# A change to a kernel

A Trainium2 kernel in raw Bass. Each change is traced through the code before it is run; then its result is given, and at the end why.

## The inputs

The reference program's inputs, by name, type and shape:

~~~text
x: float32 [64, 32, 512]
itok_B_0_7: int32 [64]
itok_B_2182_4065: int32 [64]
_lenS: int32 [64]
L0_cond_W_sess: float32 [8, 32, 64]
L0_cond_b_sess: float32 [8, 64]
L0_cond_W2: float32 [64, 32]
L0_cond_b2: float32 [32]
L0_ffn_A: float32 [4, 16, 512]
L0_ffn_B: float32 [4, 512, 16]
L0_ffn_Wr: float32 [4, 512]
L1_cond_W: float32 [512, 512]
L1_cond_Wr: float32 [8, 512]
L1_cond_A: float32 [8, 16, 512]
L1_cond_B: float32 [8, 512, 16]
L1_ffn_W_base: float32 [512, 512]
L1_ffn_b_base: float32 [512]
L1_ffn_enc0: float32 [32, 512]
L1_ffn_enc1: float32 [8, 512]
L1_ffn_coefs0: float32 [3, 512, 32]
L1_ffn_coefs1: float32 [3, 512, 8]
L1_ffn_mask0: bool [3, 512, 32]
L1_ffn_mask1: bool [3, 512, 8]
~~~

## The kernel

This version passes the check below. Parts that the changes do not touch are left out, as marked.

~~~python
from contextlib import ExitStack
import numpy as np
import concourse.bass as bass
from concourse import mybir
class Tile:
    def __init__(self, n, c, ring, total):
        self.n, self.c, self.ring, self.total = n, c, ring, total
        self.slot = c % ring
    def __add__(self, d):
        return Tile(self.n, self.c + d, self.ring, self.total)
    def __sub__(self, d):
        return self + (-d)
    @property
    def real(self):
        return self.n is not None or 0 <= self.c < self.total
    def count(self, per_tile=1, more=0):
        if self.n is None:
            return per_tile * self.c + more
        return self.n * (per_tile * self.ring) + (per_tile * self.c + more)
    def round(self, per_round, more=0):
        if self.n is None:
            return per_round * (self.c // self.ring) + more
        return self.n * per_round + (per_round * (self.c // self.ring) + more)
    def after(self, d):
        return self.n is not None or self.c >= d
def run_tiles(eng, ring, total, first, last, body, head=None):
    head = head or 2 * ring - 1
    rounds = (total - 2 - head) // ring
    stop = head + rounds * ring
    for c in range(first, head):
        body(Tile(None, c, ring, total))
    with eng.Fori(0, rounds) as n:
        for c in range(head, head + ring):
            body(Tile(n, c, ring, total))
    for c in range(stop, last + 1):
        body(Tile(None, c, ring, total))
def adaln_ffn(nc, x, session_ids, seq_lens, channel_counts, W_sess, b_sess, W2, b2, A0, B0, Wr0,
# ... lines 38 to 40 left out
    ALU = mybir.AluOpType
    ACT = mybir.ActivationFunctionType
    X = mybir.AxisListType.X
    ds = bass.ds
    NB, C, T = x.shape
    S, _, H = W_sess.shape
    P = 128
    QB = P // C
    NT = NB // QB
    NC = T // P
    E0, R = A0.shape[0], A0.shape[1]
    E1 = A1.shape[0]
    D = T
    K0, K1 = E0 * R, E1 * R
    NM = K0 + E0
    R0, R1 = enc0.shape[0], enc1.shape[0]
    RE = R0 + R1
    NE = coefs0.shape[0]
    L1C = K1 + E1
    NX = L1C + D
    HX = NX // 2
    OA = HX - L1C
    LANG_BIAS, SCALE0, SCALE1, NEG = 5.0, 4.0, 2.0, -3.0e38
    WARM_UP, KEEP_UP = 12, 6
    HP = P // 2
# ... lines 66 to 69 left out
    with ctx:
        def sb(name, shape, dt=fp32):
            return ctx.enter_context(nc.sbuf_tensor(name, shape, dt))
        def sem(name):
            return ctx.enter_context(nc.semaphore(name))
        bank = [ctx.enter_context(nc.psum_tensor(f"bank{k}", [P, 512], fp32)) for k in range(8)]
# ... lines 76 to 110 left out
        enc = sb("enc", [P, D])
        coef = sb("coef", [P, NE * NC, RE])
        mask = sb("mask", [P, NE * NC, RE], u8)
        wsum = sb("wsum", [P, NC, P])
        g_t = sb("g_t", [P, D])
        w_h, w_l = (select[:, k * NB:(k + 1) * NB, :].rearrange("p b c -> p (b c)").rearrange("p (k n) -> p k n", k=NC)
                    for k in range(2))
        wb_h = sb("wb_h", [P, NC, D], f32r)
# ... lines 119 to 121 left out
        b0_t = sb("b0_t", [P, E0 * NC, R])
        b0_h = sb("b0_h", [P, NC, 2, K0], f32r)
        b0_l = sb("b0_l", [P, NC, 2, K0], f32r)
        b1_h = sb("b1_h", [P, NC, K1], f32r)
        b1_l = sb("b1_l", [P, NC, K1], f32r)
        mxh = sb("mxh", [P, NC, NX], f32r)
        mxl = sb("mxl", [P, NC, NX], f32r)
        bmh = sb("bmh", [P, NX], f32r)
        bml = sb("bml", [P, NX], f32r)
        m2h = sb("m2h", [P, D], f32r)
        m2l = sb("m2l", [P, D], f32r)
        bias_b = sb("bias_b", [P, D])
        xn = sb("xn", [P, 2, 2, T])
        xg = [sb(f"xg{k}", [P, 2, T], f32r) for k in range(2)]
        wg_up = [sb(f"wg_up{k}", [P, 2, QB // 2, H], f32r) for k in range(2)]
        wg_low = [sb(f"wg_low{k}", [P, QB // 2, H], f32r) for k in range(2)]
        hact = sb("hact", [P, 2, 2, T])
        ysum = sb("ysum", [P, 2, NC, QB, C])
        y0 = sb("y0", [P, 2, NC, QB, C])
        mid = sb("mid", [P, NT, NM])
        r0 = [sb(f"r0_{k}", [P, NT, E0]) for k in range(7)]
        s0 = [sb(f"s0_{k}", [P, NT]) for k in range(8)]
        gates0 = sb("gates0", [P, NT, E0])
        lang = sb("lang", [P, NT, E1])
        xs = dft_sb
        xth = [sb(f"xth{k}", [P, NC, P], f32r) for k in range(3)]
        xtl = [sb(f"xtl{k}", [P, NC, P], f32r) for k in range(3)]
        gm = sb("gm", [P, 3, 2, K0])
        gmt = [sb(f"gmt{k}", [P, P], f32r) for k in range(3)]
        gh = sb("gh", [P, 3, K1])
        ght_h = [sb(f"ght_h{k}", [P, P], f32r) for k in range(3)]
        ght_l = [sb(f"ght_l{k}", [P, P], f32r) for k in range(3)]
        r1 = [sb(f"r1_{k}", [P, E1]) for k in range(8)]
        s1 = [sb(f"s1_{k}", [P, 1]) for k in range(9)]
        o_sb = wbase_nat
        ids_in, lens_in, sess_in, bsess_in, w2_in, b2_in = map(sem, ("ids_in", "lens_in", "sess_in", "bsess_in", "w2_in", "b2_in"))
        routers_in, coef_in, dft_in, enc_in = map(sem, ("routers_in", "coef_in", "dft_in", "enc_in"))
        wbase_in, w_in, a1_in, b1_in, b0_in, bias_in = map(sem, ("wbase_in", "w_in", "a1_in", "b1_in", "b0_in", "bias_in"))
# ... lines 160 to 167 left out
        routersT_saved, wsum_step = sem("routersT_saved"), sem("wsum_step")
        w_h_ready, w_split, b1_split = sem("w_h_ready"), sem("w_split"), sem("b1_split")
        b0_split = [sem(f"b0_split{k}") for k in range(2)]
        wbh_saved = sem("wbh_saved")
        x1_in = [sem(f"x1_in{k}") for k in range(2)]
        xh_ready, xl_ready, wb_ready = sem("xh_ready"), sem("xl_ready"), sem("wb_ready")
        a_done, h_ready = sem("a_done"), sem("h_ready")
        y_done, ysum_ready, y0_ready = sem("y_done"), sem("ysum_ready"), sem("y0_ready")
        mid_done, mid_saved = sem("mid_done"), sem("mid_saved")
        g_done, g_saved, wb_done, wb_saved = sem("g_done"), sem("g_saved"), sem("wb_done"), sem("wb_saved")
        a1t_done, a1h_ready, a1l_ready, wr1_split = sem("a1t_done"), sem("a1h_ready"), sem("a1l_ready"), sem("wr1_split")
        m1_done, mx_ready, mxh_ready, mxl_ready = sem("m1_done"), sem("mx_ready"), sem("mxh_ready"), sem("mxl_ready")
        m2_done, m2h_ready, m2l_ready = sem("m2_done"), sem("m2h_ready"), sem("m2l_ready")
# ... lines 181 to 186 left out
        gh_ready, ght_done, ghth_ready, ghtl_ready = sem("gh_ready"), sem("ght_done"), sem("ghth_ready"), sem("ghtl_ready")
        out_done, out_saved, half_saved, gate1 = sem("out_done"), sem("out_saved"), sem("half_saved"), sem("gate1")
        stored = [sem(f"stored{k}") for k in range(3)]
        bank_a, bank_y, bank_mid = bank[0:2], bank[2:4], bank[4]
        slots = [(bank[0], bank[1]), (bank[2], bank[3]), (bank[4], bank[5])]
        bank_g, bank_x = bank[6], bank[7]
        bank_bm = bank[5], bank[3]
        bank_wb = bank[4:8]
        bank_small, bank_g_t, bank_a1 = bank[2], bank[3], bank[5]
        psum_hbias = bank_small[:, 0:NB]
        psum_routers = bank_small[:, NB:NB + NC * (NM + E1)].rearrange("p (k n) -> p k n", k=NC)
        def select_part(engine, k):
            n = NB // 2
            return engine.tensor_tensor(
                select[:, k * n:(k + 1) * n, :],
                id_sel[:, :, :].rearrange("p j b -> p (j b)")[:, k * n:(k + 1) * n].unsqueeze(2).to_broadcast([P, n, C]),
                delta[:, :].unsqueeze(1).to_broadcast([P, n, C]), ALU.mult)
        block = ctx.enter_context(nc.Block())
        @block.sync
        def _(sp):
            def load(t):
                if not t.real:
                    return
                if t.after(2):
                    sp.wait_ge(xl_ready, t.count(2, -2))
                for half in range(2):
                    sp.dma_start(xn[half * HP:(half + 1) * HP, t.slot, :, :],
                                 x_groups[:, ds(t.count(), 1), :, :].squeeze(1)).then_inc(x1_in[t.slot], 16)
            def double_w(first, last, doubled):
                for j in range(2):
                    here, there = slice(j * HP, (j + 1) * HP), slice((1 - j) * HP, (2 - j) * HP)
                    sp.dma_start(w_up[there, first:last, j, :], w_up[here, first:last, j, :]).then_inc(doubled, 16)
            sp.dma_start(id_b[:, :], session_ids.partition_broadcast(P)).then_inc(ids_in, 16)
            sp.dma_start(cc_b[:, :], channel_counts.partition_broadcast(P)).then_inc(ids_in, 16)
            sp.dma_start(w_sess[:, :, :], W_sess.rearrange("(j s) c h -> (s c) j h", j=2)).then_inc(sess_in, 16)
            load(Tile(None, 0, 2, NT))
            sp.dma_start(b_sess2[:, :, :], b_sess.unsqueeze(1).to_broadcast([S, 2, H])).then_inc(bsess_in, 16)
            sp.dma_start(routers[0:K0, :], A0.rearrange("e r t -> (e r) t")).then_inc(routers_in, 16)
            sp.dma_start(routers[K0:NM, :], Wr0).then_inc(routers_in, 16)
# ... lines 226 to 228 left out
            sp.wait_ge(zeroed, 8 + QB)
            sp.dma_start(w2_blk[0:H, 0:C], W2).then_inc(w2_in, 16)
            sp.dma_start(w2_blk[H:2 * H, C:2 * C], W2).then_inc(w2_in, 16)
            sp.dma_start(enc[0:R0, :], enc0).then_inc(enc_in, 16)
            sp.dma_start(enc[R0:RE, :], enc1).then_inc(enc_in, 16)
            sp.wait_ge(wsel_saved, 3)
            double_w(0, 4, first_doubled)
            load(Tile(None, 1, 2, NT))
            sp.wait_ge(wsel_saved, 12)
            double_w(4, NT, rest_doubled)
            load(Tile(None, 2, 2, NT))
            load(Tile(None, 3, 2, NT))
            load(Tile(None, 4, 2, NT))
            sp.dma_start(a1_nat[:, :], A1.rearrange("e r d -> (e r) d")).then_inc(a1_in, 16)
            for k in range(2):
                sp.dma_start(w_nat[:, k * NC // 2:(k + 1) * NC // 2, :],
                             W.rearrange("(k p) n -> p k n", p=P)[:, k * NC // 2:(k + 1) * NC // 2, :]).then_inc(w_in, 16)
                load(Tile(None, 5 + k, 2, NT))
            sp.dma_start(b1_t[:, :, :], B1.rearrange("e (k p) r -> p (e k) r", p=P)).then_inc(b1_in, 16)
            load(Tile(None, 7, 2, NT))
            sp.dma_start(b0_t[:, :, :], B0.rearrange("e (k p) r -> p (e k) r", p=P)).then_inc(b0_in, 16)
            sp.dma_start(bias_b[:, :], b_base.partition_broadcast(P)).then_inc(bias_in, 16)
            run_tiles(sp, 2, NT, 8, NT - 1, load, head=8)
            sp.wait_ge(g_done, 1)
            def load2(t):
                if not t.real:
                    return
                if t.after(3):
                    sp.wait_ge(xt_done, t.count(1, -2))
                sp.dma_start(xs[:, t.slot, :], x_tiles[:, ds(t.count(), 1), :].squeeze(1)).then_inc(x2_in[t.slot], 16)
            def store(t):
                if not t.real:
                    return
                sp.wait_ge(half_saved, t.count(1, 1))
                if t.n is None and t.c == NT - 1:
                    sp.dma_start(out_tiles[:, t.c, 0:OA], o_sb[:, t.slot, 0:OA]).then_inc(stored[t.slot], 16)
                    sp.wait_ge(out_saved, NT)
                    sp.dma_start(out_tiles[:, t.c, OA:D], o_sb[:, t.slot, OA:D]).then_inc(stored[t.slot], 16)
                    return
                sp.wait_ge(out_saved, t.count(1, 1))
                sp.dma_start(out_tiles[:, ds(t.count(), 1), :].squeeze(1), o_sb[:, t.slot, :]).then_inc(stored[t.slot], 16)
            def step(t):
                load2(t + 2)
                store(t - 2)
# ... lines 273 to 276 left out
        def _(pool):
# ... lines 278 to 308 left out
            def spread_w(t):
                if not t.real:
                    return
                if t.after(2):
                    pool.wait_ge(a_done, t.count(2, -2))
                if t.n is None and t.c == 0:
                    pool.wait_ge(pair_ready, 1)
                    pool.wait_ge(wsel_saved, 3)
                    pool.wait_ge(first_doubled, 32)
                if t.n is None and t.c == 3:
                    pool.wait_ge(wsel_saved, 12)
                    pool.wait_ge(rest_doubled, 32)
                up = [P, 2, QB // 2, H]
                g.tensor_tensor(wg_up[t.slot][:, :, :, :], w_up[:, ds(t.count(), 1), :, :].squeeze(1).unsqueeze(2).to_broadcast(up),
                                pair[:, :].unsqueeze(1).unsqueeze(3).to_broadcast(up), ALU.mult).then_inc(wb_ready, 1)
                low = [P, QB // 2, H]
                g.tensor_tensor(wg_low[t.slot][:, :, :], w_low[:, ds(t.count(), 1), :].to_broadcast(low),
                                pair[:, :].unsqueeze(2).to_broadcast(low), ALU.mult).then_inc(wb_ready, 1)
            def mask_y(t):
                if not t.real:
                    return
                pool.wait_ge(ysum_ready, t.count(1, 1))
                if t.after(2):
                    pool.wait_ge(mid_done, t.count(1, -1))
                g.tensor_tensor(y0[:, t.slot, :, :, :], ysum[:, t.slot, :, :, :],
                                t_mask[:, :, ds(t.count(QB), QB)].unsqueeze(3).to_broadcast([P, NC, QB, C]),
                                ALU.mult).then_inc(y0_ready, 1)
            def step(t):
                spread_w(t + 1)
                mask_y(t - 1)
            run_tiles(pool, 2, NT, -1, NT + 1, step)
            def gate_l0(t):
                if not t.real:
                    return
                if t.after(3):
                    pool.wait_ge(gmt_done, t.count(1, -2))
                shape = [P, 2, E0, R]
                g.tensor_tensor(gm[:, t.slot, :, :].rearrange("p a (e r) -> p a e r", e=E0),
                                mid[:, ds(t.count(), 1), 0:K0].rearrange("p a (e r) -> p a e r", e=E0).to_broadcast(shape),
                                gates0[:, ds(t.count(), 1), :].unsqueeze(3).to_broadcast(shape),
                                ALU.mult).then_inc(gm_ready, 1)
# ... lines 350 to 352 left out
        def _(act):
            a = nc.scalar
            act.wait_ge(consts, 5)
            a.activation(table[:, 0:1], p_col[:, :], ACT.Gelu).then_inc(table_used, 1)
            act.dma_start(wbase_nat[:, :, :], W_base.rearrange("(k p) n -> p k n", p=P)).then_inc(wbase_in, 16)
            for dst, src in ((coef, (coefs0, coefs1)), (mask, (mask0, mask1))):
                act.dma_start(dst[:, :, 0:R0], src[0].rearrange("e (k p) r -> p (e k) r", p=P)).then_inc(coef_in, 16)
                act.dma_start(dst[:, :, R0:RE], src[1].rearrange("e (k p) r -> p (e k) r", p=P)).then_inc(coef_in, 16)
            act.dma_start(dft_sb[:, :, :], dft.rearrange("(k p) n -> p k n", p=P)).then_inc(dft_in, 16)
            def split_x(t):
                act.wait_ge(x1_in[t.slot], t.round(32, 32))
                a.activation(xg[t.slot][:, :, :], xn[:, t.slot, :, :], ACT.Copy).then_inc(xh_ready, 1)
            def gelu(t):
                if (t + 2).real and not t.real:
                    split_x(t + 2)
                if not t.real:
                    return
                for j in range(2):
                    act.wait_ge(a_done, t.count(2, j + 1))
                    if t.after(2) and j == 0:
                        act.wait_ge(y_done, t.count(1, -1))
                    a.activation(hact[:, t.slot, j, :], bank_a[j][:, :], ACT.Gelu,
                                 bias=h_bias[:, ds(t.count(2, j), 1)]).then_inc(h_ready, 1)
                if (t + 2).real:
                    split_x(t + 2)
            def save_wsel(k):
                act.wait_ge(wsel_done, k + 1)
                four = slice(k * 4, (k + 1) * 4)
                gathered = bank[k][:, :].rearrange("p (g a h) -> p g a h", g=4, a=2)
                for j in range(2):
                    half = slice(j * HP, (j + 1) * HP)
                    a.activation(w_up[half, four, j, :], gathered[half, :, 0, :], ACT.Copy).then_inc(wsel_saved, 1)
                a.activation(w_low[:, four, :], gathered[:, :, 1, :], ACT.Copy).then_inc(wsel_saved, 1)
            split_x(Tile(None, 0, 2, NT))
            save_wsel(0)
            save_wsel(1)
            save_wsel(2)
            save_wsel(3)
            split_x(Tile(None, 1, 2, NT))
            act.wait_ge(small_done, 1)
            for k in range(2):
                a.activation(h_bias[k * H:(k + 1) * H, :], psum_hbias[k * H:(k + 1) * H, k:NB:2],
                             ACT.Copy).then_inc(hbias_saved, 1)
            act.wait_ge(hbias_saved, 2)
            act.wait_ge(g_done, 1)
            a.activation(g_t[:, :], bank_g_t[:, :], ACT.Copy).then_inc(g_saved, 1)
            gelu(Tile(None, 0, 2, NT))
            for m in range(NC):
                act.wait_ge(wb_done, m + 1)
                a.activation(wb_h[:, m, :], bank_wb[m][:, :], ACT.Copy).then_inc(wbh_saved, 1)
            gelu(Tile(None, 1, 2, NT))
            def gelu_and_w(t):
                gelu(t)
                if t.n is None and t.c >= NT - 2:
                    act.wait_ge(w_in, 32)
                    for k in range(2 * (t.c - NT + 2), 2 * (t.c - NT + 3)):
                        a.activation(w_h[:, k, :], w_nat[:, k, :], ACT.Copy).then_inc(w_h_ready, 1)
            run_tiles(act, 2, NT, 2, NT - 1, gelu_and_w)
            a.activation(table[:, 1:2], p_col[:, :], ACT.Sigmoid).then_inc(table_used, 1)
            act.wait_ge(a1t_done, 1)
            a.activation(mxh[:, :, 0:K1], bank_a1[:, :].rearrange("p (k n) -> p k n", k=NC), ACT.Copy).then_inc(a1h_ready, 1)
# ... lines 414 to 421 left out
            def step(t):
                u = t + 1
                if u.real:
                    act.wait_ge(xt_done, u.count(1, 1))
                    if u.after(3):
                        act.wait_ge(x_done, u.count(1, -2))
                    a.activation(xth[u.slot][:, :, :], bank_x[:, :].rearrange("p (k n) -> p k n", k=NC),
                                 ACT.Copy).then_inc(xth_ready, 1)
                u = t + 1
                if u.real:
                    act.wait_ge(gmt_done, u.count(1, 1))
                    a.activation(gmt[u.slot][:, :], bank_g[:, P:2 * P], ACT.Copy).then_inc(gmth_ready, 1)
                u = t - 1
                if u.real:
                    act.wait_ge(gap1_ready, u.count(1, 1))
                    a.activation(s1[5][:, :], s1[2][:, :], ACT.Sigmoid, scale=-1.0).then_inc(exp1_ready, 1)
                    a.activation(s1[6][:, :], s1[2][:, :], ACT.Sigmoid).then_inc(exp1_ready, 1)
                u = t - 1
                if u.real:
                    act.wait_ge(ght_done, u.count(1, 1))
                    if u.after(3):
                        act.wait_ge(out_done, u.count(2, -4))
                    a.activation(ght_h[u.slot][:, :], bank_g[:, 0:P], ACT.Copy).then_inc(ghth_ready, 1)
# ... lines 445 to 450 left out
        def _(dve):
# ... lines 452 to 482 left out
            def step(t):
                u = t + 1
                if u.real:
                    dve.wait_ge(xh_ready, u.count(1, 1))
                    for j in range(2):
                        low = slice((1 - j) * HP, (2 - j) * HP)
                        v.tensor_tensor(xg[u.slot][low, j, :], xn[low, u.slot, j, :], xg[u.slot][low, j, :].bitcast(fp32),
                                        ALU.subtract).then_inc(xl_ready, 1)
                u = t - 1
                if u.real:
                    dve.wait_ge(y_done, u.count(1, 1))
                    if u.after(2):
                        dve.wait_ge(y0_ready, u.count(1, -1))
                    v.tensor_tensor(ysum[:, u.slot, :, :, :].rearrange("p k b c -> p (k b) c"),
                                    bank_y[u.slot][:, :].rearrange("p (n c) -> p n c", c=C),
                                    b2_b[:, :].unsqueeze(1).to_broadcast([P, NC * QB, C]), ALU.add).then_inc(ysum_ready, 1)
                u = t - 2
                if u.real:
                    dve.wait_ge(mid_done, u.count(1, 1))
                    v.tensor_copy(mid[:, ds(u.count(), 1), :].squeeze(1), bank_mid[:, 0:NM]).then_inc(mid_saved, 1)
            step(Tile(None, -1, 2, NT))
            dve.wait_ge(coef_in, 64)
            v.tensor_tensor(coef[:, :, :], coef[:, :, :], mask[:, :, :], ALU.mult).then_inc(wsum_step, 1)
            dve.wait_ge(wsum_step, 1)
            dve.wait_ge(zeroed, 8 + QB)
            v.tensor_tensor(wsum[:, :, 0:RE], coef[:, 0:NC, :], coef[:, NC:2 * NC, :], ALU.add).then_inc(wsum_step, 1)
            for e in range(2, NE):
                dve.wait_ge(wsum_step, e)
                v.tensor_tensor(wsum[:, :, 0:RE], wsum[:, :, 0:RE], coef[:, e * NC:(e + 1) * NC, :], ALU.add).then_inc(wsum_step, 1)
            step(Tile(None, 0, 2, NT))
            dve.wait_ge(hbias_saved, 2)
            v.tensor_copy(routersT[:, :, :], psum_routers).then_inc(routersT_saved, 1)
            dve.wait_ge(lens_in, 16)
            for k in range(NC):
                v.tensor_scalar(t_mask[:, k, :], sl_b[:, :], t_col[:, k:k + 1], None, ALU.is_gt).then_inc(prep, 1)
            dve.wait_ge(b2_in, 16)
            step(Tile(None, 1, 2, NT))
            def wb_low(m):
                dve.wait_ge(wbh_saved, m + 1)
                v.tensor_tensor(wb_l[:, m, :], bank_wb[m][:, :], wb_h[:, m, :].bitcast(fp32), ALU.subtract).then_inc(wb_saved, 1)
            wb_low(0)
            def split_scaled(parts, src, scale, s):
                src = src[:, :, :].rearrange("p (e k) r -> p k e r", k=NC)
                high, low = (part.rearrange("p k (e r) -> p k e r", r=R) for part in parts)
                v.tensor_scalar(high, src, scale, None, ALU.mult).then_inc(s, 1)
                dve.wait_ge(s, 1)
                for k in range(NC):
                    v.scalar_tensor_tensor(low[:, k], src[:, k], scale, high[:, k].bitcast(fp32), ALU.mult,
                                           ALU.subtract).then_inc(s, 1)
            def step_and_weights(t):
                step(t)
                if t.n is None and 2 <= t.c < NC + 1:
                    wb_low(t.c - 1)
                if t.n is None and t.c in (NT - 2, NT - 1):
                    for k in range(2 * (t.c - NT + 2), 2 * (t.c - NT + 3)):
                        dve.wait_ge(w_h_ready, k + 1)
                        v.tensor_tensor(w_l[:, k, :], w_nat[:, k, :], w_h[:, k, :].bitcast(fp32), ALU.subtract).then_inc(w_split, 1)
                if t.n is None and t.c == NT - 3:
                    dve.wait_ge(b1_in, 16)
                    split_scaled((b1_h[:, :, :], b1_l[:, :, :]), b1_t, SCALE1, b1_split)
                if t.n is None and t.c == NT:
                    dve.wait_ge(b0_in, 16)
                    for k in range(2):
                        split_scaled((b0_h[:, :, k, :], b0_l[:, :, k, :]), b0_t, SCALE0, b0_split[k])
            run_tiles(dve, 2, NT, 2, NT + 1, step_and_weights, head=NC + 1)
            done = [0]
            def then(ins, s):
                done[0] += 1
                ins.then_inc(s, 1)
                dve.wait_ge(s, done[0])
# ... lines 553 to 556 left out
            def over(s):
                return s[:, :].unsqueeze(2).to_broadcast(wide)
            def first_max(values, top, eq, ranked, best, hot):
                then(v.tensor_reduce(top[:, :], values, X, ALU.max), route0)
                then(v.tensor_tensor(eq[:, :, :], values, over(top), ALU.is_equal), route0)
                then(v.tensor_tensor(ranked[:, :, :], eq[:, :, :], rev, ALU.mult), route0)
                then(v.tensor_reduce(best[:, :], ranked[:, :, :], X, ALU.max), route0)
                then(v.tensor_tensor(hot[:, :, :], ranked[:, :, :], over(best), ALU.is_equal), route0)
# ... lines 565 to 569 left out
            then(v.tensor_tensor(r0[5][:, :, :], r0[2][:, :, :], over(s0[5]), ALU.mult), route0)
            then(v.tensor_tensor(r0[6][:, :, :], r0[4][:, :, :], over(s0[6]), ALU.mult), route0)
            v.tensor_tensor(gates0[:, :, :], r0[5][:, :, :], r0[6][:, :, :], ALU.add).then_inc(gates0_ready, 1)
            v.tensor_copy(mxh[:, :, K1:L1C], routersT[:, :, NM:NM + E1]).then_inc(wr1_split, 1)
            dve.wait_ge(wr1_split, 1)
            v.tensor_tensor(mxl[:, :, K1:L1C], routersT[:, :, NM:NM + E1], mxh[:, :, K1:L1C].bitcast(fp32),
                            ALU.subtract).then_inc(wr1_split, 1)
# ... lines 577 to 601 left out
            def chained(u, steps):
                if u.real:
                    dve.wait_ge(route1, u.count(ROUTE1, steps))
            def output(u, h):
                if u.real:
                    dve.wait_ge(out_done, u.count(2, h + 1))
                    if u.after(3) and h == 0:
                        dve.wait_ge(stored[u.slot], u.round(16))
                    cols, src = ((slice(0, OA), slots[u.slot][0][:, L1C:HX]), (slice(OA, D), slots[u.slot][1][:, 0:HX]))[h]
                    v.tensor_tensor(o_sb[:, u.slot, cols], src, bias_b[:, cols], ALU.add).then_inc((half_saved, out_saved)[h], 1)
# ... lines 612 to 687 left out
        def _(pe):
            mm = nc.tensor.matmul
            def gather(first, last):
                for t in range(first, last):
                    for j in range(2):
                        done = mm(bank[t // 4][:, (t % 4) * 2 * H:(t % 4 + 1) * 2 * H],
                                  select[:, j * NB + t * QB:j * NB + (t + 1) * QB, :].rearrange("p b c -> p (b c)"),
                                  w_sess2[:, j, :, :].rearrange("p a h -> p (a h)"), start=(j == 0), stop=(j == 1))
                    if t % 4 == 3:
                        done.then_inc(wsel_done, 1)
# ... lines 698 to 717 left out
                last = nc.tensor.transpose(psum_routers[:, k, :], routers[:, k * P:(k + 1) * P], ident[0:n, 0:n])
            last.then_inc(small_done, 1)
            pe.wait_ge(dft_in, 16)
            pe.wait_ge(wsum_step, NE)
            pe.wait_ge(wsel_saved, 12)
            for k in range(NC):
                last = mm(bank_g_t[:, :], wsum[:, k, :], dft_sb[:, k, :], start=(k == 0), stop=(k == NC - 1))
            last.then_inc(g_done, 1)
            def step(t):
                u = t
                if u.real:
                    pe.wait_ge(xl_ready, u.count(2, 2))
                    pe.wait_ge(wb_ready, u.count(2, 2))
                    for j in range(2):
                        up = slice(j * HP, (j + 1) * HP)
                        if u.after(1):
                            pe.wait_ge(h_ready, u.count(2, j - 1))
                        else:
                            pe.wait_ge(wsel_saved, 3 * j + 3)
                        mm(bank_a[j][:, :], wg_up[u.slot][:, j, :, :].rearrange("p b h -> p (b h)"), xg[u.slot][:, j, :],
                           start=True, stop=False)
                        mm(bank_a[j][:, :], wg_low[u.slot][up, :, :].rearrange("p b h -> p (b h)"), xg[u.slot][up, j, :],
                           start=False, stop=True).then_inc(a_done, 1)
                u = t - 1
                if u.real:
                    if u.after(2):
                        pe.wait_ge(ysum_ready, u.count(1, -1))
                    elif u.c == 0:
                        pe.wait_ge(w2_in, 32)
                        pe.wait_ge(routersT_saved, 1)
                    else:
                        pe.wait_ge(g_saved, 1)
                    for j in range(2):
                        pe.wait_ge(h_ready, u.count(2, j + 1))
                        for k in range(NC):
                            last = mm(bank_y[u.slot][:, k * P + j * 2 * C:k * P + (j + 1) * 2 * C],
                                      hact[:, u.slot, j, k * P:(k + 1) * P], w2_blk[:, :], start=True, stop=True)
                    last.then_inc(y_done, 1)
                u = t - 2
                if u.real:
                    pe.wait_ge(y0_ready, u.count(1, 1))
                    if u.after(1):
                        pe.wait_ge(mid_saved, u.count())
                    if u.n is None and u.c == 0:
                        pe.wait_ge(wb_saved, 1)
                    for k in range(NC):
                        last = mm(bank_mid[:, 0:NM], y0[:, u.slot, k, :, :].rearrange("p b c -> p (b c)"),
                                  routersT[:, k, 0:NM], start=(k == 0), stop=(k == NC - 1))
                    last.then_inc(mid_done, 1)
            step(Tile(None, 0, 2, NT))
            pe.wait_ge(enc_in, 32)
            pe.wait_ge(g_saved, 1)
            for m in range(NC):
                mm(bank_wb[m][:, :], enc[:, m * P:(m + 1) * P], g_t[:, :], start=False, stop=True).then_inc(wb_done, 1)
            step(Tile(None, 1, 2, NT))
            run_tiles(pe, 2, NT, 2, NT, step)
            pe.wait_ge(a1_in, 16)
            pe.wait_ge(wb_saved, NC)
            for k in range(NC):
                last = nc.tensor.transpose(bank_a1[:, k * P:(k + 1) * P], a1_nat[:, k * P:(k + 1) * P], ident[:, :])
            last.then_inc(a1t_done, 1)
            def split_product(dst, lhs, rhs, cols, ready=None):
                parts = [(lhs[0], rhs[0]), (lhs[0], rhs[1]), (lhs[1], rhs[0])]
                for k in range(NC):
                    if ready is not None:
                        pe.wait_ge(ready, k + 1)
                    for part, (a, b) in enumerate(parts):
                        last = mm(dst, a(k), b[:, k, cols], start=(k == 0 and part == 0), stop=(k == NC - 1 and part == 2))
                return last
            def product_m1(d):
                at = slice(d * P, (d + 1) * P)
                split_product(bank[d][:, :], [lambda k, w=w: w[:, k, at] for w in (w_h, w_l)], (wb_h, wb_l),
                              slice(0, D), w_split).then_inc(m1_done, 1)
            product_m1(0)
            step(Tile(None, NT + 1, 2, NT))
            for d in range(1, NC):
                product_m1(d)
            pe.wait_ge(b1_split, 1 + NC)
# ... lines 796 to 872 left out
_INS = ["x", "itok_B_0_7", "itok_B_2182_4065", "_lenS", "L0_cond_W_sess", "L0_cond_b_sess", "L0_cond_W2", "L0_cond_b2",
        "L0_ffn_A", "L0_ffn_B", "L0_ffn_Wr", "L1_cond_W", "L1_cond_Wr", "L1_cond_A", "L1_cond_B", "L1_ffn_W_base",
        "L1_ffn_b_base", "L1_ffn_enc0", "L1_ffn_enc1", "L1_ffn_coefs0", "L1_ffn_coefs1", "L1_ffn_mask0", "L1_ffn_mask1"]
def half_irfft(n):
    t = np.arange(n)
    rows = [np.full(n, 1.0 / np.sqrt(n))]
    for m in range(1, (n - 1) // 2 + 1):
        angle = 2.0 * np.pi * ((m * t) % n) / n
        rows += [np.sqrt(2.0 / n) * np.cos(angle), np.sqrt(2.0 / n) * np.sin(angle)]
    if n % 2 == 0:
        rows.append(np.where(t % 2 == 0, 1.0, -1.0) / np.sqrt(n))
    return (0.5 * np.stack(rows)).astype(np.float32)
def kernel(**inputs):
# ... lines 886 to 893 left out
    args = [nc.dram_tensor(n, a.shape, mybir.dt.from_np(a.dtype), kind="ExternalInput").ap() for n, a in arrays.items()]
    out = nc.dram_tensor("out_0", arrays["in_x"].shape, mybir.dt.float32, kind="ExternalOutput").ap()
# ... lines 896 to 899 left out
~~~

## The check

Each version is built for the chip and then run in the instruction-level simulator with its race detector on. The run must end, and the outputs must be finite and agree with the reference within bounds. A version can fail by a data race, a semaphore race, a deadlock, NaN or inf, wrong values, a read of memory that it has not written, or a refusal by the build. The simulator fills memory that was never written with NaN and refuses most reads of bytes that still belong to an earlier tile.

## Change 1, to the kernel above

~~~diff
--- before.py
+++ after.py
@@ -112,7 +112,6 @@
         coef = sb("coef", [P, NE * NC, RE])
         mask = sb("mask", [P, NE * NC, RE], u8)
         wsum = sb("wsum", [P, NC, P])
-        g_t = sb("g_t", [P, D])
         w_h, w_l = (select[:, k * NB:(k + 1) * NB, :].rearrange("p b c -> p (b c)").rearrange("p (k n) -> p k n", k=NC)
                     for k in range(2))
         wb_h = sb("wb_h", [P, NC, D], f32r)
@@ -126,31 +125,30 @@
         b1_l = sb("b1_l", [P, NC, K1], f32r)
         mxh = sb("mxh", [P, NC, NX], f32r)
         mxl = sb("mxl", [P, NC, NX], f32r)
+        enc_up, enc_low, g_parts = (mxl[:, k, 0:D] for k in range(3))
         bmh = sb("bmh", [P, NX], f32r)
         bml = sb("bml", [P, NX], f32r)
         m2h = sb("m2h", [P, D], f32r)
         m2l = sb("m2l", [P, D], f32r)
         bias_b = sb("bias_b", [P, D])
-        xn = sb("xn", [P, 2, 2, T])
-        xg = [sb(f"xg{k}", [P, 2, T], f32r) for k in range(2)]
-        wg_up = [sb(f"wg_up{k}", [P, 2, QB // 2, H], f32r) for k in range(2)]
-        wg_low = [sb(f"wg_low{k}", [P, QB // 2, H], f32r) for k in range(2)]
-        hact = sb("hact", [P, 2, 2, T])
-        ysum = sb("ysum", [P, 2, NC, QB, C])
-        y0 = sb("y0", [P, 2, NC, QB, C])
+        xn = sb("xn", [P, 3, 2, T])
+        xg = [sb(f"xg{k}", [P, 2, T], f32r) for k in range(3)]
+        wg_up = [sb(f"wg_up{k}", [P, 2, QB // 2, H], f32r) for k in range(3)]
+        wg_low = [sb(f"wg_low{k}", [P, QB // 2, H], f32r) for k in range(3)]
+        hact = sb("hact", [P, 3, 2, T])
+        ysum = sb("ysum", [P, 3, NC, QB, C])
+        y0 = sb("y0", [P, 3, NC, QB, C])
         mid = sb("mid", [P, NT, NM])
         r0 = [sb(f"r0_{k}", [P, NT, E0]) for k in range(7)]
         s0 = [sb(f"s0_{k}", [P, NT]) for k in range(8)]
         gates0 = sb("gates0", [P, NT, E0])
         lang = sb("lang", [P, NT, E1])
         xs = dft_sb
-        xth = [sb(f"xth{k}", [P, NC, P], f32r) for k in range(3)]
-        xtl = [sb(f"xtl{k}", [P, NC, P], f32r) for k in range(3)]
+        xth, xtl = ([buf[:, part, :].rearrange("p (k n) -> p k n", k=NC) for buf in xg] for part in range(2))
         gm = sb("gm", [P, 3, 2, K0])
-        gmt = [sb(f"gmt{k}", [P, P], f32r) for k in range(3)]
+        gmt = [buf[:, :, :].rearrange("p b h -> p (b h)") for buf in wg_low]
         gh = sb("gh", [P, 3, K1])
-        ght_h = [sb(f"ght_h{k}", [P, P], f32r) for k in range(3)]
-        ght_l = [sb(f"ght_l{k}", [P, P], f32r) for k in range(3)]
+        ght_h, ght_l = ([buf[:, part, :, :].rearrange("p b h -> p (b h)") for buf in wg_up] for part in range(2))
         r1 = [sb(f"r1_{k}", [P, E1]) for k in range(8)]
         s1 = [sb(f"s1_{k}", [P, 1]) for k in range(9)]
         o_sb = wbase_nat
@@ -169,12 +167,13 @@
         w_h_ready, w_split, b1_split = sem("w_h_ready"), sem("w_split"), sem("b1_split")
         b0_split = [sem(f"b0_split{k}") for k in range(2)]
         wbh_saved = sem("wbh_saved")
-        x1_in = [sem(f"x1_in{k}") for k in range(2)]
+        x1_in = [sem(f"x1_in{k}") for k in range(3)]
         xh_ready, xl_ready, wb_ready = sem("xh_ready"), sem("xl_ready"), sem("wb_ready")
         a_done, h_ready = sem("a_done"), sem("h_ready")
         y_done, ysum_ready, y0_ready = sem("y_done"), sem("ysum_ready"), sem("y0_ready")
         mid_done, mid_saved = sem("mid_done"), sem("mid_saved")
-        g_done, g_saved, wb_done, wb_saved = sem("g_done"), sem("g_saved"), sem("wb_done"), sem("wb_saved")
+        g_done, g_up_saved, g_low_saved, wb_done, wb_saved = map(sem, ("g_done", "g_up_saved", "g_low_saved", "wb_done", "wb_saved"))
+        enc_up_ready, enc_low_ready = sem("enc_up_ready"), sem("enc_low_ready")
         a1t_done, a1h_ready, a1l_ready, wr1_split = sem("a1t_done"), sem("a1h_ready"), sem("a1l_ready"), sem("wr1_split")
         m1_done, mx_ready, mxh_ready, mxl_ready = sem("m1_done"), sem("mx_ready"), sem("mxh_ready"), sem("mxl_ready")
         m2_done, m2h_ready, m2l_ready = sem("m2_done"), sem("m2h_ready"), sem("m2l_ready")
@@ -187,7 +186,7 @@
         gh_ready, ght_done, ghth_ready, ghtl_ready = sem("gh_ready"), sem("ght_done"), sem("ghth_ready"), sem("ghtl_ready")
         out_done, out_saved, half_saved, gate1 = sem("out_done"), sem("out_saved"), sem("half_saved"), sem("gate1")
         stored = [sem(f"stored{k}") for k in range(3)]
-        bank_a, bank_y, bank_mid = bank[0:2], bank[2:4], bank[4]
+        bank_a, bank_y, bank_mid = bank[0:2], (bank[2], bank[3], bank[5]), bank[4]
         slots = [(bank[0], bank[1]), (bank[2], bank[3]), (bank[4], bank[5])]
         bank_g, bank_x = bank[6], bank[7]
         bank_bm = bank[5], bank[3]
@@ -207,8 +206,8 @@
             def load(t):
                 if not t.real:
                     return
-                if t.after(2):
-                    sp.wait_ge(xl_ready, t.count(2, -2))
+                if t.after(3):
+                    sp.wait_ge(xl_ready, t.count(2, -4))
                 for half in range(2):
                     sp.dma_start(xn[half * HP:(half + 1) * HP, t.slot, :, :],
                                  x_groups[:, ds(t.count(), 1), :, :].squeeze(1)).then_inc(x1_in[t.slot], 16)
@@ -219,7 +218,6 @@
             sp.dma_start(id_b[:, :], session_ids.partition_broadcast(P)).then_inc(ids_in, 16)
             sp.dma_start(cc_b[:, :], channel_counts.partition_broadcast(P)).then_inc(ids_in, 16)
             sp.dma_start(w_sess[:, :, :], W_sess.rearrange("(j s) c h -> (s c) j h", j=2)).then_inc(sess_in, 16)
-            load(Tile(None, 0, 2, NT))
             sp.dma_start(b_sess2[:, :, :], b_sess.unsqueeze(1).to_broadcast([S, 2, H])).then_inc(bsess_in, 16)
             sp.dma_start(routers[0:K0, :], A0.rearrange("e r t -> (e r) t")).then_inc(routers_in, 16)
             sp.dma_start(routers[K0:NM, :], Wr0).then_inc(routers_in, 16)
@@ -229,26 +227,28 @@
             sp.wait_ge(zeroed, 8 + QB)
             sp.dma_start(w2_blk[0:H, 0:C], W2).then_inc(w2_in, 16)
             sp.dma_start(w2_blk[H:2 * H, C:2 * C], W2).then_inc(w2_in, 16)
-            sp.dma_start(enc[0:R0, :], enc0).then_inc(enc_in, 16)
-            sp.dma_start(enc[R0:RE, :], enc1).then_inc(enc_in, 16)
+            for half in range(2):
+                sp.dma_start(enc[half * HP:half * HP + R0, :], enc0).then_inc(enc_in, 16)
+                sp.dma_start(enc[half * HP + R0:half * HP + RE, :], enc1).then_inc(enc_in, 16)
+            load(Tile(None, 0, 3, NT))
             sp.wait_ge(wsel_saved, 3)
             double_w(0, 4, first_doubled)
-            load(Tile(None, 1, 2, NT))
+            load(Tile(None, 1, 3, NT))
             sp.wait_ge(wsel_saved, 12)
             double_w(4, NT, rest_doubled)
-            load(Tile(None, 2, 2, NT))
-            load(Tile(None, 3, 2, NT))
-            load(Tile(None, 4, 2, NT))
+            load(Tile(None, 2, 3, NT))
+            load(Tile(None, 3, 3, NT))
+            load(Tile(None, 4, 3, NT))
             sp.dma_start(a1_nat[:, :], A1.rearrange("e r d -> (e r) d")).then_inc(a1_in, 16)
             for k in range(2):
                 sp.dma_start(w_nat[:, k * NC // 2:(k + 1) * NC // 2, :],
                              W.rearrange("(k p) n -> p k n", p=P)[:, k * NC // 2:(k + 1) * NC // 2, :]).then_inc(w_in, 16)
-                load(Tile(None, 5 + k, 2, NT))
+                load(Tile(None, 5 + k, 3, NT))
             sp.dma_start(b1_t[:, :, :], B1.rearrange("e (k p) r -> p (e k) r", p=P)).then_inc(b1_in, 16)
-            load(Tile(None, 7, 2, NT))
+            load(Tile(None, 7, 3, NT))
             sp.dma_start(b0_t[:, :, :], B0.rearrange("e (k p) r -> p (e k) r", p=P)).then_inc(b0_in, 16)
             sp.dma_start(bias_b[:, :], b_base.partition_broadcast(P)).then_inc(bias_in, 16)
-            run_tiles(sp, 2, NT, 8, NT - 1, load, head=8)
+            run_tiles(sp, 3, NT, 8, NT - 1, load, head=8)
             sp.wait_ge(g_done, 1)
             def load2(t):
                 if not t.real:
@@ -309,13 +309,13 @@
             def spread_w(t):
                 if not t.real:
                     return
-                if t.after(2):
-                    pool.wait_ge(a_done, t.count(2, -2))
+                if t.after(3):
+                    pool.wait_ge(a_done, t.count(2, -4))
                 if t.n is None and t.c == 0:
                     pool.wait_ge(pair_ready, 1)
                     pool.wait_ge(wsel_saved, 3)
                     pool.wait_ge(first_doubled, 32)
-                if t.n is None and t.c == 3:
+                if t.n is None and t.c == 4:
                     pool.wait_ge(wsel_saved, 12)
                     pool.wait_ge(rest_doubled, 32)
                 up = [P, 2, QB // 2, H]
@@ -328,15 +328,15 @@
                 if not t.real:
                     return
                 pool.wait_ge(ysum_ready, t.count(1, 1))
-                if t.after(2):
-                    pool.wait_ge(mid_done, t.count(1, -1))
+                if t.after(3):
+                    pool.wait_ge(mid_done, t.count(1, -2))
                 g.tensor_tensor(y0[:, t.slot, :, :, :], ysum[:, t.slot, :, :, :],
                                 t_mask[:, :, ds(t.count(QB), QB)].unsqueeze(3).to_broadcast([P, NC, QB, C]),
                                 ALU.mult).then_inc(y0_ready, 1)
             def step(t):
                 spread_w(t + 1)
                 mask_y(t - 1)
-            run_tiles(pool, 2, NT, -1, NT + 1, step)
+            run_tiles(pool, 3, NT, -1, NT + 1, step)
             def gate_l0(t):
                 if not t.real:
                     return
@@ -354,6 +354,7 @@
             a = nc.scalar
             act.wait_ge(consts, 5)
             a.activation(table[:, 0:1], p_col[:, :], ACT.Gelu).then_inc(table_used, 1)
+            act.wait_ge(ids_in, 32)
             act.dma_start(wbase_nat[:, :, :], W_base.rearrange("(k p) n -> p k n", p=P)).then_inc(wbase_in, 16)
             for dst, src in ((coef, (coefs0, coefs1)), (mask, (mask0, mask1))):
                 act.dma_start(dst[:, :, 0:R0], src[0].rearrange("e (k p) r -> p (e k) r", p=P)).then_inc(coef_in, 16)
@@ -369,8 +370,8 @@
                     return
                 for j in range(2):
                     act.wait_ge(a_done, t.count(2, j + 1))
-                    if t.after(2) and j == 0:
-                        act.wait_ge(y_done, t.count(1, -1))
+                    if t.after(3) and j == 0:
+                        act.wait_ge(y_done, t.count(1, -2))
                     a.activation(hact[:, t.slot, j, :], bank_a[j][:, :], ACT.Gelu,
                                  bias=h_bias[:, ds(t.count(2, j), 1)]).then_inc(h_ready, 1)
                 if (t + 2).real:
@@ -383,31 +384,33 @@
                     half = slice(j * HP, (j + 1) * HP)
                     a.activation(w_up[half, four, j, :], gathered[half, :, 0, :], ACT.Copy).then_inc(wsel_saved, 1)
                 a.activation(w_low[:, four, :], gathered[:, :, 1, :], ACT.Copy).then_inc(wsel_saved, 1)
-            split_x(Tile(None, 0, 2, NT))
             save_wsel(0)
             save_wsel(1)
             save_wsel(2)
             save_wsel(3)
-            split_x(Tile(None, 1, 2, NT))
+            act.wait_ge(enc_in, 64)
+            a.activation(enc_up, enc[:, :], ACT.Copy).then_inc(enc_up_ready, 1)
             act.wait_ge(small_done, 1)
             for k in range(2):
                 a.activation(h_bias[k * H:(k + 1) * H, :], psum_hbias[k * H:(k + 1) * H, k:NB:2],
                              ACT.Copy).then_inc(hbias_saved, 1)
             act.wait_ge(hbias_saved, 2)
+            split_x(Tile(None, 0, 3, NT))
             act.wait_ge(g_done, 1)
-            a.activation(g_t[:, :], bank_g_t[:, :], ACT.Copy).then_inc(g_saved, 1)
-            gelu(Tile(None, 0, 2, NT))
+            a.activation(g_parts, bank_g_t[:, :], ACT.Copy).then_inc(g_up_saved, 1)
+            split_x(Tile(None, 1, 3, NT))
+            gelu(Tile(None, 0, 3, NT))
             for m in range(NC):
                 act.wait_ge(wb_done, m + 1)
                 a.activation(wb_h[:, m, :], bank_wb[m][:, :], ACT.Copy).then_inc(wbh_saved, 1)
-            gelu(Tile(None, 1, 2, NT))
+            gelu(Tile(None, 1, 3, NT))
             def gelu_and_w(t):
                 gelu(t)
                 if t.n is None and t.c >= NT - 2:
                     act.wait_ge(w_in, 32)
                     for k in range(2 * (t.c - NT + 2), 2 * (t.c - NT + 3)):
                         a.activation(w_h[:, k, :], w_nat[:, k, :], ACT.Copy).then_inc(w_h_ready, 1)
-            run_tiles(act, 2, NT, 2, NT - 1, gelu_and_w)
+            run_tiles(act, 3, NT, 2, NT - 1, gelu_and_w)
             a.activation(table[:, 1:2], p_col[:, :], ACT.Sigmoid).then_inc(table_used, 1)
             act.wait_ge(a1t_done, 1)
             a.activation(mxh[:, :, 0:K1], bank_a1[:, :].rearrange("p (k n) -> p k n", k=NC), ACT.Copy).then_inc(a1h_ready, 1)
@@ -491,8 +494,8 @@
                 u = t - 1
                 if u.real:
                     dve.wait_ge(y_done, u.count(1, 1))
-                    if u.after(2):
-                        dve.wait_ge(y0_ready, u.count(1, -1))
+                    if u.after(3):
+                        dve.wait_ge(y0_ready, u.count(1, -2))
                     v.tensor_tensor(ysum[:, u.slot, :, :, :].rearrange("p k b c -> p (k b) c"),
                                     bank_y[u.slot][:, :].rearrange("p (n c) -> p n c", c=C),
                                     b2_b[:, :].unsqueeze(1).to_broadcast([P, NC * QB, C]), ALU.add).then_inc(ysum_ready, 1)
@@ -500,7 +503,6 @@
                 if u.real:
                     dve.wait_ge(mid_done, u.count(1, 1))
                     v.tensor_copy(mid[:, ds(u.count(), 1), :].squeeze(1), bank_mid[:, 0:NM]).then_inc(mid_saved, 1)
-            step(Tile(None, -1, 2, NT))
             dve.wait_ge(coef_in, 64)
             v.tensor_tensor(coef[:, :, :], coef[:, :, :], mask[:, :, :], ALU.mult).then_inc(wsum_step, 1)
             dve.wait_ge(wsum_step, 1)
@@ -509,18 +511,26 @@
             for e in range(2, NE):
                 dve.wait_ge(wsum_step, e)
                 v.tensor_tensor(wsum[:, :, 0:RE], wsum[:, :, 0:RE], coef[:, e * NC:(e + 1) * NC, :], ALU.add).then_inc(wsum_step, 1)
-            step(Tile(None, 0, 2, NT))
+            dve.wait_ge(wsum_step, NE)
+            v.tensor_copy(wsum[:, :, HP:HP + RE], wsum[:, :, 0:RE]).then_inc(wsum_step, 1)
+            dve.wait_ge(enc_up_ready, 1)
+            v.tensor_tensor(enc_low[0:HP, :], enc[0:HP, :], enc_up[0:HP, :].bitcast(fp32), ALU.subtract).then_inc(enc_low_ready, 1)
             dve.wait_ge(hbias_saved, 2)
             v.tensor_copy(routersT[:, :, :], psum_routers).then_inc(routersT_saved, 1)
             dve.wait_ge(lens_in, 16)
             for k in range(NC):
                 v.tensor_scalar(t_mask[:, k, :], sl_b[:, :], t_col[:, k:k + 1], None, ALU.is_gt).then_inc(prep, 1)
             dve.wait_ge(b2_in, 16)
-            step(Tile(None, 1, 2, NT))
+            step(Tile(None, -1, 3, NT))
+            dve.wait_ge(g_up_saved, 1)
+            v.tensor_tensor(g_parts[HP:P, :], bank_g_t[HP:P, :], g_parts[HP:P, :].bitcast(fp32), ALU.subtract).then_inc(g_low_saved, 1)
+            step(Tile(None, 0, 3, NT))
+            step(Tile(None, 1, 3, NT))
             def wb_low(m):
                 dve.wait_ge(wbh_saved, m + 1)
                 v.tensor_tensor(wb_l[:, m, :], bank_wb[m][:, :], wb_h[:, m, :].bitcast(fp32), ALU.subtract).then_inc(wb_saved, 1)
             wb_low(0)
+            wb_low(1)
             def split_scaled(parts, src, scale, s):
                 src = src[:, :, :].rearrange("p (e k) r -> p k e r", k=NC)
                 high, low = (part.rearrange("p k (e r) -> p k e r", r=R) for part in parts)
@@ -531,8 +541,8 @@
                                            ALU.subtract).then_inc(s, 1)
             def step_and_weights(t):
                 step(t)
-                if t.n is None and 2 <= t.c < NC + 1:
-                    wb_low(t.c - 1)
+                if t.n is None and 2 <= t.c < NC:
+                    wb_low(t.c)
                 if t.n is None and t.c in (NT - 2, NT - 1):
                     for k in range(2 * (t.c - NT + 2), 2 * (t.c - NT + 3)):
                         dve.wait_ge(w_h_ready, k + 1)
@@ -544,7 +554,7 @@
                     dve.wait_ge(b0_in, 16)
                     for k in range(2):
                         split_scaled((b0_h[:, :, k, :], b0_l[:, :, k, :]), b0_t, SCALE0, b0_split[k])
-            run_tiles(dve, 2, NT, 2, NT + 1, step_and_weights, head=NC + 1)
+            run_tiles(dve, 3, NT, 2, NT + 1, step_and_weights)
             done = [0]
             def then(ins, s):
                 done[0] += 1
@@ -718,7 +728,7 @@
                 last = nc.tensor.transpose(psum_routers[:, k, :], routers[:, k * P:(k + 1) * P], ident[0:n, 0:n])
             last.then_inc(small_done, 1)
             pe.wait_ge(dft_in, 16)
-            pe.wait_ge(wsum_step, NE)
+            pe.wait_ge(wsum_step, NE + 1)
             pe.wait_ge(wsel_saved, 12)
             for k in range(NC):
                 last = mm(bank_g_t[:, :], wsum[:, k, :], dft_sb[:, k, :], start=(k == 0), stop=(k == NC - 1))
@@ -740,13 +750,13 @@
                            start=False, stop=True).then_inc(a_done, 1)
                 u = t - 1
                 if u.real:
-                    if u.after(2):
-                        pe.wait_ge(ysum_ready, u.count(1, -1))
+                    if u.after(3):
+                        pe.wait_ge(ysum_ready, u.count(1, -2))
                     elif u.c == 0:
                         pe.wait_ge(w2_in, 32)
                         pe.wait_ge(routersT_saved, 1)
                     else:
-                        pe.wait_ge(g_saved, 1)
+                        pe.wait_ge(*((g_low_saved, 1), (wb_saved, 2))[u.c - 1])
                     for j in range(2):
                         pe.wait_ge(h_ready, u.count(2, j + 1))
                         for k in range(NC):
@@ -764,13 +774,16 @@
                         last = mm(bank_mid[:, 0:NM], y0[:, u.slot, k, :, :].rearrange("p b c -> p (b c)"),
                                   routersT[:, k, 0:NM], start=(k == 0), stop=(k == NC - 1))
                     last.then_inc(mid_done, 1)
-            step(Tile(None, 0, 2, NT))
-            pe.wait_ge(enc_in, 32)
-            pe.wait_ge(g_saved, 1)
+            step(Tile(None, 0, 3, NT))
+            pe.wait_ge(enc_up_ready, 1)
+            pe.wait_ge(enc_low_ready, 1)
+            pe.wait_ge(g_low_saved, 1)
             for m in range(NC):
-                mm(bank_wb[m][:, :], enc[:, m * P:(m + 1) * P], g_t[:, :], start=False, stop=True).then_inc(wb_done, 1)
-            step(Tile(None, 1, 2, NT))
-            run_tiles(pe, 2, NT, 2, NT, step)
+                at = slice(m * P, (m + 1) * P)
+                mm(bank_wb[m][:, :], enc_up[:, at], g_parts, start=False, stop=False)
+                mm(bank_wb[m][:, :], enc_low[0:HP, at], g_parts[0:HP, :], start=False, stop=True).then_inc(wb_done, 1)
+            step(Tile(None, 1, 3, NT))
+            run_tiles(pe, 3, NT, 2, NT, step)
             pe.wait_ge(a1_in, 16)
             pe.wait_ge(wb_saved, NC)
             for k in range(NC):
@@ -789,7 +802,7 @@
                 split_product(bank[d][:, :], [lambda k, w=w: w[:, k, at] for w in (w_h, w_l)], (wb_h, wb_l),
                               slice(0, D), w_split).then_inc(m1_done, 1)
             product_m1(0)
-            step(Tile(None, NT + 1, 2, NT))
+            step(Tile(None, NT + 1, 3, NT))
             for d in range(1, NC):
                 product_m1(d)
             pe.wait_ge(b1_split, 1 + NC)
~~~

### Trace

1. Hunks in diff order.
- `g_t` goes. `enc_up, enc_low, g_parts` become views of `mxl[:, 0..2, 0:D]`.
- `xn`, `xg`, `wg_up`, `wg_low`, `hact`, `ysum`, `y0` grow from 2 slots to 3. `xth/xtl`, `gmt` and `ght_h/ght_l` become views of `xg`, `wg_low` and `wg_up`.
- `x1_in` has three semaphores. `g_saved` splits into `g_up_saved` and `g_low_saved`; `enc_up_ready` and `enc_low_ready` are new.
- `bank_y` becomes banks 2, 3, 5.
- SP: `load` waits three tiles back, `enc` is loaded twice, and `run_tiles` takes ring 3 with `head=8`.
- Pool: waits three back, the `rest_doubled` wait moves to tile 4, ring 3.
- ACT: an added `ids_in` wait, an `enc_up` copy, moved `split_x` calls, ring 3.
- DVE: `step` calls move, `wsum` is duplicated, `enc_low` and `g_parts` are formed, `wb_low` shifts by one, and `run_tiles` takes ring 3 without `head=NC + 1`.
- PE: the `wsum_step` bound rises by one, `bank_y` gets new first waits, the `bank_wb` product becomes two matmuls, ring 3.

2. Sizes. `gathered` has g=4 and a=2 over 512 columns, so H=64. `bank_x` viewed as `(k n)` gives NC=4, so T=D=512. `w_h` needs NB*C = NC*D = 2048, and NB*C = NT*128, so NT=16. Four `save_wsel` calls of four tiles agree.

3. New views. `xg[k][:, part, :]` is 512 columns, that is 4 x 128. `wg_low[k]` flattens to QB/2*H = 128 with QB=4, C=32; each `wg_up[k]` part is also 128. Can the second phase overwrite a slot that PE still reads? ACT waits `xt_done` and `gmt_done`, which PE posts after its phase-one matmuls, and the Trainium skill (PSUM page) has matmuls start and complete in program order. That closes the printed writes; the `xtl` and `ght_l` writes are left out.

4. x ring. Tile 3 loads slot 0 once `xl_ready >= 2*3-4 = 2`, so tile 0 is split. In the loop rounds = (16-2-8)//3 = 2 and stop = 14, covering tiles 8..13, then 14 and 15. Tile 8 is slot 2, and `round(32, 32)` is 32*2+32 = 96, its third load. `split_x(t+2)` follows `a_done` of t, so tile t-1, the previous holder of that `xg` slot, has been read. The count holds.

5. Pool. `spread_w(4)` runs at step t=3. Pool's head is 5, so t=3 is unrolled and the wait at `t.c == 4` is emitted. Tiles 0..3 need only `double_w(0, 4)`. `mask_y(3)` waits `mid_done >= 1`, which is tile 0.

6. `g` product. `wsum_step` reaches 1+1+(NE-2) = NE, and the copy makes NE+1, matching PE. `g_parts` rows 0..63 stay high parts; rows 64..127 become bank minus high part, after `g_up_saved`. The first matmul gives high*high plus high*low, the second low*high, with `enc_low` read only on the written rows 0:HP. Both use `start=False`, as the one matmul did; what fills the bank beforehand is left out. PE waits `enc_up_ready`, `enc_low_ready`, `g_low_saved`. `mxl` is rewritten later by DVE, after DVE has met `wbh_saved`, which follows `wb_done`.

7. Bank 5 is now both `bank_wb[1]` and the y bank of slot 2. Could tile 2's y land before bank 5 is saved? At u.c=2 PE waits `(wb_saved, 2)`, posted by `wb_low(1)`. At the other end, `bank_a1` writes bank 5 after tile 14's y. PE's step 16 waits `y0_ready >= 15`, Pool posts that after `ysum_ready >= 15`, and this follows DVE's read of tile 14. That orders the two.

8. Early order. PE step(0) needs `xl_ready` 2, from DVE step(-1), which needs ACT `split_x(0)` after `hbias_saved`. DVE copies `wsum` before its own `hbias_saved` wait. `enc_up` precedes `small_done`; `g_up_saved` precedes gelu(0). DVE step(1) needs y of tile 0, from PE step(1), which needs `xl_ready` 4 from DVE step(0). No cycle appears.

9. DVE `run_tiles(dve, 3, NT, 2, NT + 1, step_and_weights)`. Before: ring 2, head 5, rounds = (16-2-5)//2 = 4, stop = 13; the unrolled tail was 13..17. Now: head = 2*3-1 = 5, rounds = 9//3 = 3, stop = 5+9 = 14. The tail is 14, 15, 16, 17. The unrolled front is 2, 3, 4, so `wb_low(2)` and `wb_low(3)` at c=2, 3 are emitted and `wb_saved` reaches 4. Which of the other conditions survive? `t.c in (NT - 2, NT - 1)` is 14, 15, unrolled, so `w_split` is posted. `t.c == NT` is 16, unrolled, so `b0_split` is posted.

10. The remaining condition is `if t.n is None and t.c == NT - 3:`, which is c=13 with no loop register. Tile 13 now falls in the loop: the body is built with c=5, 6, 7 and a non-None n, and its last trip n=2, c=7 counts 3*2+7 = 13. There `t.n is None` is false while Python builds the body, and c is 7, not 13. So `split_scaled((b1_h..., b1_l...), b1_t, SCALE1, b1_split)` is never emitted. Neither the `b1_in` wait nor any `b1_split` increment exists on the printed path.

11. Who waits? PE runs `pe.wait_ge(b1_split, 1 + NC)`, needing 5, right after the `product_m1` calls. Those need `w_split` and `wb_saved`, both posted, so PE reaches the wait. `split_scaled` is the only printed poster of `b1_split`, and the semaphore stays at 0. PE stops there. It never reads the unwritten `b1_h`, so the uninitialised-read outcome is shut out by the same wait.

12. Does ACT lose anything likewise? Its head is 5, stop 14, and its tests use `t.c >= NT - 2`, so `w_h` copies at 14 and 15 survive. SP's tail has no condition in `load`.

13. Forecast: the slot counts, bank 5 and the `g` product hold on the printed lines. The lost `NT - 3` block is certain on every schedule: PE waits for `b1_split` 5 with nothing to raise it, so the run should end in a hang.

Verdict before the run: it deadlocks (chance of passing: 3 in 100).

### Result

The version deadlocked.

~~~text
DeadlockException: Deadlock detected!
simulate(): machine quiescent with 22 timeline(s) still parked — deadlock:
  core 0 I-1094: parked on SemWait { wait: SyncWait { sync_type: semaphore, id: 170, ant_name: Some("m2h_ready"), wait_mode: sem_ge_imm, wait_value: Some(1), wait_reg: None }, receive_overhead_ns: 7 }
  core 0 I-156: parked on SemWait { wait: SyncWait { sync_type: semaphore, id: 182, ant_name: Some("xt_done"), wait_mode: sem_ge_imm, wait_value: Some(1), wait_reg: None }, receive_overhead_ns: 0 }
  core 0 I-2082: parked on SemWait { wait: SyncWait { sync_type: semaphore, id: 137, ant_name: Some("b1_split"), wait_mode: sem_ge_imm, wait_value: Some(5), wait_reg: None }, receive_overhead_ns: 12 }
  core 0 I-439: parked on SemWait { wait: SyncWait { sync_type: semaphore, id: 186, ant_name: Some("gmt_done"), wait_mode: sem_ge_imm, wait_value: Some(1), wait_reg: None }, receive_overhead_ns: 35 }
  core 0 I-699: parked on SemWait { wait: SyncWait { sync_type: semaphore, id: 169, ant_name: Some("m2_done"), wait_mode: sem_ge_imm, wait_value: Some(1), wait_reg: None }, receive_overhead_ns: 8 }
[cut]
~~~

## Trying a fix

Step 10 found it and step 11 named the stop: `b1_split` parked at 5 in I-2082 (22 parked, list cut). The ring-3 `run_tiles(dve, ...)` call rolled tile 13 into the loop. `head=NC` gives stop 4 + 3*3 = 13, unrolling 13 without reordering the weight splits.

~~~diff
--- before.py
+++ after.py
@@ -555,5 +555,5 @@
                     for k in range(2):
                         split_scaled((b0_h[:, :, k, :], b0_l[:, :, k, :]), b0_t, SCALE0, b0_split[k])
-            run_tiles(dve, 3, NT, 2, NT + 1, step_and_weights)
+            run_tiles(dve, 3, NT, 2, NT + 1, step_and_weights, head=NC)
             done = [0]
             def then(ins, s):
~~~

Rounds are (16-2-4)//3 = 3, so tiles 13 to 17 are unrolled and `b1_split` reaches 5. The front still holds 2 and 3 for `wb_low`. The loop body starts at c=4, whose `u = t - 1` is 3, so `after(3)` holds on every trip. The remaining risk is a second fault behind the hang, most likely where left-out second-phase lines use the new views of `xg`, `wg_up` and `wg_low`. Chance of passing: 85 in 100.

The patched version passed the check.

The pass confirms that unrolling tile 13 was enough: DVE now emits the `b1_in` wait and the five `b1_split` increments at the tile where the passing kernel had them. It cures the fault: the ring of three stays, and only an explicit `head`, which the change had dropped, comes back with another value. The patched version was not run on a chip. Moving the guard to `NT - 2`, unrolled under either head, would be another place to mend, untested.

## Why change 1 failed

The deciding rule comes from `run_tiles` and the guard: inside `Fori` the body is built with `n` set, so a block under `t.n is None` exists only if its tile falls in the front or the tail. Ring 2 with `head=NC + 1` kept tile 13 in the tail. A chip would hang too (not run): the increments are absent from the program, and the Trainium skill's debugging page lists unsatisfiable semaphore waits as a cause of hangs.

The trace in hindsight. The forecast was right, by the true cause. Step 10 decided it, and step 11 carried it to the wait on PE.

Step 12 is false in "SP's tail has no condition in `load`": `load` tests `t.real` and `t.after(3)`. Both hold for tiles 14 and 15, so nothing is lost.

Step 3 rests on left-out lines for the `xt_done` and `gmt_done` posters and for the `xtl` and `ght_l` writes; step 6 does for the bank contents before `start=False`. The deadlock settles neither. The patched version's pass shows no checker fault there.

To carry over. When a change alters the ring, head or tile count of a loop that is partly unrolled, or the tile number in a guard, recompute `stop` and check that every block guarded by `t.n is None` and a fixed tile number still falls in the unrolled front or tail.
